# A change to a kernel

A Trainium2 kernel in raw Bass. Each change is traced through the code before it is run; then its result is given, and at the end why.

## The inputs

From the reference program:

~~~python
kernel_name = 'mk_gps_d1_gnn_r8_9af66a'
~~~

The reference program's inputs, by name, type and shape:

~~~text
x: float32 [12500, 256]
src: int32 [200000]
dst: int32 [200000]
edge_weight: float32 [200000]
L0_gnn_W_l: float32 [256, 256]
L0_gnn_b_l: float32 [256]
L0_gnn_W_r: float32 [256, 256]
L0_mix_Wq: float32 [256, 256]
L0_mix_Wk: float32 [256, 256]
L0_mix_Wv: float32 [256, 256]
L0_mix_Wm: float32 [256, 256]
L0_mix_W1: float32 [512, 512]
L0_mix_W2: float32 [512, 256]
L0_mix_g1: float32 [256]
L0_mix_b1: float32 [256]
L0_mix_g2: float32 [256]
L0_mix_b2: float32 [256]
L0_ffn_attention_mask: float32 [8, 1, 1, 512]
L0_ffn_wr: float32 [256, 1]
L0_ffn_br: float32 [1]
L0_ffn_w1: float32 [256, 1024]
L0_ffn_b1: float32 [1024]
L0_ffn_w2: float32 [1024, 256]
L0_ffn_b2: float32 [256]
~~~

## The kernel

This version passes the check below. Parts that the changes do not touch are left out, as marked.

~~~python
import numpy as np
import concourse.bass as bass
from concourse import mybir
from contextlib import ExitStack
f32 = mybir.dt.float32
f16 = mybir.dt.float16
f32r = mybir.dt.float32r
i32 = mybir.dt.int32
ALU = mybir.AluOpType
ACT = mybir.ActivationFunctionType
AX = mybir.AxisListType
P = 128
N, D, E = 12500, 256, 200000
NBLK = -(-N // P)
NPAD = NBLK * P
LASTROWS = N - (NBLK - 1) * P
NSUP = NBLK // 2
SB = 2 * P
TPG = 4
GE = TPG * P
KG, MG = 2, 6
NG = NSUP * (KG + MG)
RING = 6
FULLG, RESTE = E // GE, E % GE
CH = -(-NG // P)
# ... lines 26 to 28 left out
DH = D // HEADS
# ... lines 30 to 36 left out
NDIG = 32 // DIGIT
CAND = (1 << DIGIT) - 1
FSTEPS = -(-NSEL // 2)
# ... lines 40 to 45 stand in the diff
assert NBLK % 2 == 0 and NSEL % 2 == 1 and NBLK % BPB == 0 and NG * GE >= E and NG <= CH * P
assert 0 < LASTC < P and KG * 3 == RING and MG == RING
def past(i, k):
    return not isinstance(i, int) or i >= k
def steps(eng, body, n, unroll, tail=0):
    for i in range(min(unroll, n)):
        body(i, i, 0)
    end = (n - tail) // unroll
    if end > 1:
        with eng.Fori(1, end) as j:
            for s in range(unroll):
                body(j * unroll + s, s, j)
    for i in range(max(end, 1) * unroll, n):
        body(i, i % unroll, i // unroll)
def alone(eng, stood):
    eng.sem_inc(stood, 1)
class Chain:
    def __init__(self, eng, sem):
        self.eng, self.sem, self.base, self.n = eng, sem, 0, 0
    def at(self, base):
        self.base, self.n = base, 0
    def link(self, ins):
        self.n += 1
        ins.then_inc(self.sem, 1)
        self.eng.wait_ge(self.sem, self.base + self.n)
def build(nc, x, src, dst, W_l, b_l, W_r, Wq, Wk, Wv, Wm, W1, W2, g1, b1, g2, b2, wr, br, w1, fb1, w2, fb2, out):
    ds = bass.ds
    ctx = ExitStack()
    with ctx:
        def sb(name, shape, dt=f32):
            return ctx.enter_context(nc.sbuf_tensor(name, shape, dt))
        def sem(name):
            return ctx.enter_context(nc.semaphore(name))
        xtab = nc.dram_tensor("xtab", (NPAD, 2 * D), f16, kind="Internal").ap()
        bounds_d = nc.dram_tensor("bounds_d", (CH * P, 2), i32, kind="Internal").ap()
# ... lines 81 to 84 left out
        def rows(t, i, n=2):
            return t.rearrange("(b p) c -> p b c", p=P)[:, ds(i, n) if not isinstance(i, int) else slice(i, i + n), :]
        def turned(t, i):
            return t[ds(i, 1) if not isinstance(i, int) else slice(i, i + 1), :, :].rearrange("o p c -> p (o c)")
        def flat(v):
            return v.rearrange("p a b -> p (a b)")
        with nc.sbuf_tensor("agg", [P, NBLK, AGW], f32) as agg:
            pass
        def ln_sent(eng, n):
            for k in range(LNT):
                if len(range(k, n, LNT)):
                    eng.wait_ge(ln_out[k], 16 * len(range(k, n, LNT)))
        split_raw = sb("split_raw", [P, NBLK, AGW], f32r)
        gath_raw = sb("gath_raw", [P, RING * TPG * GROW // 2])
        gath = gath_raw[:, :].bitcast(f16).rearrange("p (s c) -> p s c", c=GROW)
# ... lines 100 to 106 left out
        dstF = sb("dstF", [P, NG, TPG])
        srcI = sb("srcI", [P, NG, TPG], i32)
        rstd = sb("rstd", [P, NBLK])
        nmr = sb("nmr", [P, NBLK])
        res_s = sb("res_s", [P, NBLK])
        res_b = sb("res_b", [P, NBLK])
        wtok = sb("wtok", [P, NBLK])
# ... lines 114 to 121 left out
        fb1_s = sb("fb1_s", [P, HF // P])
        ident = sb("ident", [P, P])
        ones = sb("ones", [P, P])
# ... lines 125 to 135 stand in the diff
        rcnt = sb("rcnt", [P, NBLK])
        small_i = sb("small_i", [P, 2 * CH], i32)
# ... lines 138 to 144 stand in the diff
        def part(base, a, shape):
            n = int(np.prod(shape))
            v = base[:, a:a + n]
            if len(shape) == 2:
                v = v.rearrange("p (a b) -> p a b", a=shape[0])
            if len(shape) == 3:
                v = v.rearrange("p (a b c) -> p a b c", a=shape[0], b=shape[1])
# ... lines 152 to 158 stand in the diff
        cst = sem("cst")
        stood = sem("stood")
        wts_in = sem("wts_in")
# ... lines 162 to 172 left out
        bnd_in = sem("bnd_in")
# ... lines 174 to 189 left out
        seg_done = sem("seg_done")
        seg_added = sem("seg_added")
        grp_used = sem("grp_used")
# ... lines 193 to 198 stand in the diff
        k_xnT = sem("k_xnT")
        k_kv_ps = sem("k_kv_ps")
        k_q_ps = sem("k_q_ps")
# ... lines 202 to 265 left out
        allsums = agg[:, :, :].rearrange("p b c -> p (b c)")
        ln_x = [part(allsums, m * BPB * D, (BPB, D)) for m in range(NBATCH)]
        ln_t = [gath_raw[:, s * BPB * D:(s + 1) * BPB * D].bitcast(f16).rearrange("p (b c) -> p b c", c=2 * D)
                for s in range(LNT)]
        ln_ve, ln_rc = (small[:, a:a + BPB] for a in (32, 56))
        ln_st, ln_mv = ([t[:, 2 * k:2 * k + 2, :] for k in range(2)] for t in (stats, mv))
        ln_ng, ln_v2, ln_c2, ln_f2, ln_b2, ln_g2 = ([small[:, a + 2 * k:a + 2 * k + 2] for k in range(2)]
                                                    for a in (4, 0, 8, 16, 24, 48))
        kx = [part(work, 512 * s, (2, D)) for s in range(3)]
        kxn = part(work, 1536, (2, D))
        kxT = [part(work, 2048 + 512 * s, (2, SB)) for s in range(3)]
        kmin = part(work, 3584, (2, D))
        kk_s = part(work, 4096, (2, D))
        vaug = part(work, 4608, (2, 2, P + 1))
        qmin = part(work, 5136, (2, SB))
        qout = [part(work, 5648 + 512 * s, (2, SB)) for s in range(3)]
        mx = [part(work, 512 * s, (2, D)) for s in range(2)]
        mxT = [part(work, 1024 + 512 * s, (2, SB)) for s in range(2)]
        mq = [part(work, 2048 + 512 * s, (2, SB)) for s in range(2)]
        mmsgT = part(work, 3072, (2, SB))
        mynT = part(work, 3584, (2, SB))
        mmsg = myn = part(work, 4096, (2, D))
        mh1 = part(work, 4608, (4, SB))
        mr = [part(work, 5632 + 512 * s, (2, D)) for s in range(2)]
        gr = [part(work, 512 * s, (2, D)) for s in range(4)]
        gxT = [w1_s[:, s, :].rearrange("p (a b) -> p a b", a=2) for s in range(4)]
        gma = [part(work, 2048 + 512 * s, (2, D)) for s in range(2)]
# ... lines 293 to 299 stand in the diff
        s_pos, s_q = (pool2[:, 128 * k:128 * k + NBLK].bitcast(i32) for k in (5, 6))
        s_sum = [pool2[:, 128 * k:128 * k + NBLK] for k in (7, 8)]
        s_prefix, s_add, s_m1 = (pool2[:, 1152 + k:1153 + k].bitcast(i32) for k in range(3))
        s_count = pool2[:, 1160:1161]
        sel_idx = pool2[:, 1168:1168 + NSEL].bitcast(i32)
        s_digit = pool2[:, 1280:1281 + CAND].bitcast(i32)
        s_cand, s_m, s_f = (pool2[:, 1312 + 32 * k:1312 + 32 * k + CAND].bitcast(i32) for k in range(3))
        s_step, s_counts, s_got = (pool2[:, 1408 + 32 * k:1408 + 32 * k + CAND] for k in range(3))
        s_junks = part(pool2, 18432, (CAND, NBLK))
        s_oh = [part(pool2, 15360 + 512 * k, (512,)).bitcast(f16)[:, 0:BPB * P].rearrange("p (b m) -> p b m", b=BPB)
                for k in range(2)]
        s_pc = [part(pool2, 16384 + 512 * k, (512,)).bitcast(f16)[:, 0:2 * BPB * NSEL].rearrange("p (b m) -> p b m", b=BPB)
                for k in range(2)]
        s_is = [part(pool2, 17408 + 512 * k, (BPB, NSEL)) for k in range(2)]
        fstg = [pool2[:, 1760 + 2 * k:1762 + 2 * k].bitcast(i32) for k in range(FSLOTS)]
# ... lines 315 to 322 left out
        fh_h = part(pool2r, 16384, (HF // P, SB))
        fw1_h = part(pool2r, 20480, (2, HF))
        fw2_h = part(pool2r, 20480 + 2 * HF, (HF // P, D))
# ... lines 326 to 341 stand in the diff
            g = KG * NSUP + t
            return g % RING, g // RING + i
        key_loads = [(wq_s[:, :, :], Wq.rearrange("(k p) n -> p k n", p=P)),
                     (wkv_s[:, :, 0:D], Wk.rearrange("(k p) n -> p k n", p=P)),
                     (wkv_s[:, :, D:2 * D], Wv.rearrange("(k p) n -> p k n", p=P))]
        later_loads = [(wm_s[:, :, :], Wm.rearrange("(k p) n -> p k n", p=P)),
                       (w1_s[:, :, :], W1.rearrange("(k p) n -> p k n", p=P)),
                       (w2_s[:, :, :], W2.rearrange("(k p) n -> p k n", p=P)),
                       (bl_s[:, :], b_l.unsqueeze(0).to_broadcast([P, D])),
                       (g2_s[:, :], g2.unsqueeze(0).to_broadcast([P, D])),
                       (b2_s[:, :], b2.unsqueeze(0).to_broadcast([P, D])),
                       (fb2_s[:, :], fb2.unsqueeze(0).to_broadcast([P, D])),
                       (wr_s[:, :], wr.rearrange("d o -> o d").to_broadcast([P, D])),
                       (br_s[:, :], br.unsqueeze(0).to_broadcast([P, 1])),
# ... lines 356 to 358 left out
        def bcast(v, n, w=D):
            return v.unsqueeze(1).to_broadcast([P, n, w])
        block = ctx.enter_context(nc.Block())
        @block.sync
        def _(e):
# ... lines 364 to 370 left out
            for a, t in ((0, src), (1, dst)):
                e.dma_start(edges_i[:, a, 0:CH - 1, :],
                            t[0:(CH - 1) * P * GE].rearrange("(c p e) -> p c e", p=P, e=GE)).then_inc(edges_in, 16)
            e.wait_ge(edges_pad, 2)
            o = (CH - 1) * P * GE
            for a, t in ((0, src), (1, dst)):
                e.dma_start(edges_i[0:LASTC, a, CH - 1, :],
                            t[o:FULLG * GE].rearrange("(p e) -> p e", e=GE)).then_inc(edges_in, 16)
                e.dma_start(edges_i[LASTC:LASTC + 1, a, CH - 1, 0:RESTE],
                            t[FULLG * GE:E].rearrange("(p e) -> p e", p=1)).then_inc(edges_in, 16)
# ... lines 381 to 390 left out
            e.dma_start(bounds_d.rearrange("(c p) k -> p c k", p=P),
                        small_i[:, 0:2 * CH].rearrange("p (c k) -> p c k", k=2)).then_inc(bnd_out, 16)
            e.wait_ge(tr_ps, 2 * CH + 2)
# ... lines 394 to 400 stand in the diff
            def k_io(i, s, j):
                if not (isinstance(i, int) and i >= NSUP - 2):
                    if past(i, 1):
# ... lines 404 to 421 left out
            def m_io(i, s, j):
                if not (isinstance(i, int) and i == NSUP - 1):
# ... lines 424 to 430 left out
                if not (isinstance(i, int) and i == NSUP - 1):
# ... lines 432 to 449 left out
            def g_io(i, s, j):
                if not (isinstance(i, int) and i >= NSUP - 3):
# ... lines 452 to 466 left out
        def _(e):
# ... lines 468 to 472 left out
            e.affine_select(out=ident[:, :], in_=ident[:, :], compare_op=ALU.not_equal, fill=1.0,
                            base=0, pattern=[[-1, P]], channel_multiplier=1).then_inc(cst, 1)
            e.affine_select(out=tri[:, :], in_=ones[:, :], compare_op=ALU.is_gt, fill=0.0,
                            base=0, pattern=[[1, P]], channel_multiplier=-1).then_inc(cst, 1)
            hm = headm[:, :].rearrange("p (h d) -> p h d", d=DH)
            e.affine_select(out=hm, in_=ones[:, :].rearrange("p (h d) -> p h d", d=DH), compare_op=ALU.is_ge, fill=0.0,
                            base=0, pattern=[[-DH, P // DH], [0, DH]], channel_multiplier=1).then_inc(cst, 1)
            e.wait_ge(cst, 5)
            e.affine_select(out=hm, in_=hm, compare_op=ALU.is_ge, fill=0.0,
                            base=DH - 1, pattern=[[DH, P // DH], [0, DH]], channel_multiplier=-1).then_inc(cst, 1)
            e.affine_select(out=lastvalid[:, :], in_=ones[:, 0:1], compare_op=ALU.is_gt, fill=0.0,
# ... lines 484 to 490 stand in the diff
            e.wait_ge(edges_in, 96)
            for a in range(2):
                e.tensor_copy(edges_f[:, a, :, :], edges_i[:, a, :, :]).then_inc(edges_cast, 1)
            for m in range(NBATCH):
                e.wait_ge(ln_lo, m + 1)
                end = (m + 1) * BPB * D if m < NBATCH - 1 else NBLK * AGW
                e.memset(allsums[:, m * BPB * D:end], 0.0).then_inc(agg_zero, 1)
            e.wait_ge(src_ev, CH)
            ln_sent(e, NBATCH)
            e.memset(gath[:, :, 2 * D:2 * D + 1], 1.0).then_inc(ones_set, 1)
            for g in range(NG):
                s = g % RING
                if g >= RING:
# ... lines 504 to 509 stand in the diff
                    ).then_inc(rows_in[s], 16)
            e.wait_ge(s_idx, 1)
            for s in range(2):
                e.wait_ge(ff_out[s], 32 * len(range(s, NSUP, 2)))
            def f_gather(i, s, n):
                c = sel_idx[:, ds(2 * i, n)] if not isinstance(i, int) else sel_idx[:, 2 * i:2 * i + n]
                e.tensor_copy(fstg[s][:, 0:n], c).then_inc(fstage[s], 1)
            def f_io(i, s, j):
                n = 1 if isinstance(i, int) and i == FSTEPS - 1 else 2
# ... lines 519 to 540 left out
        @block.vector
        def _(e):
            v = nc.vector
# ... lines 544 to 551 stand in the diff
                for k in range(BPB):
                    last = v.bn_stats(stats[:, k, :], ln_x[m][:, k, :])
                own.link(last)
# ... lines 555 to 558 left out
                own.link(v.tensor_scalar(ln_ve, mv[:, :, 1], LN_EPS, None, ALU.add))
                e.sem_inc(ln_ve_set, 1)
# ... lines 561 to 563 left out
                v.scalar_tensor_tensor(out=nmr[:, c], in0=mv[:, :, 0], scalar=-1.0, in1=rstd[:, c],
                                       op0=ALU.mult, op1=ALU.mult).then_inc(ln_tab, 1)
            def ln_low(m):
                e.wait_ge(ln_hi, m + 1)
                t = ln_t[m % LNT]
                v.tensor_tensor(t[:, :, D:2 * D], ln_x[m], t[:, :, 0:D], ALU.subtract).then_inc(ln_lo, 1)
            def dst_chunk(c):
                n = min(P, NG - c * P)
                e.wait_ge(tr_ps, CH + c + 1)
                v.tensor_copy(dstF[:, c * P:c * P + n, :],
                              bank((CH + c) % 8, (TPG, P)).rearrange("p t g -> p g t")[:, 0:n, :]).then_inc(tr_ev, 1)
# ... lines 575 to 579 left out
            lo_hi = small[:, 48:48 + 2 * CH].rearrange("p (c k) -> p c k", k=2)
# ... lines 581 to 584 left out
            v.tensor_copy(small_i[:, 0:2 * CH], small[:, 48:48 + 2 * CH]).then_inc(bnd_whole, 1)
# ... lines 586 to 594 left out
            v.tensor_scalar(res_s[:, :], rstd[:, :], 2.0, 1.0, ALU.mult, ALU.add).then_inc(res_set, 1)
            v.tensor_scalar(res_b[:, :], nmr[:, :], 2.0, None, ALU.mult).then_inc(res_set, 1)
            e.wait_ge(bnd_found, 2)
            v.memset(vaug[:, :, :, P:P + 1], 1.0).then_inc(k_ones, 1)
            e.wait_ge(cst, 10)
            e.wait_ge(agg_zero, NBATCH)
# ... lines 601 to 642 stand in the diff
                v.scalar_tensor_tensor(out=kk_s, in0=bank(BC), scalar=0.0, in1=kmin,
                                       op0=ALU.max, op1=ALU.add).then_inc(k_K, 1)
                e.wait_ge(k_q_ps, i + 1)
                v.tensor_scalar(qmin, bank(BB), 0.0, None, ALU.min).then_inc(k_qmin, 1)
                e.wait_ge(k_qexp, i + 1)
                if past(i, 3):
                    e.wait_ge(q_out[s], 16 * j)
                v.scalar_tensor_tensor(out=qout[s], in0=bank(BB), scalar=0.0, in1=qmin,
# ... lines 651 to 656 stand in the diff
                                       op0=ALU.mult, op1=ALU.mult)
                last = v.tensor_copy(small[:, 42 + c:43 + c], ps[:, BE, c * (P + 1) + P:(c + 1) * (P + 1)])
            last.then_inc(kvbd_set, 1)
            e.wait_ge(kvbd_set, 1)
            for c in range(2):
                last = v.tensor_scalar(kshd[:, c, :], headm[:, :].rearrange("p (h d) -> p h d", d=DH)[:, :, 0],
                                       small[:, 42 + c:43 + c], None, ALU.mult)
            last.then_inc(kvbd_set, 1)
            def norm_stats(src, k, var_sem, base):
                own.at(base)
# ... lines 667 to 673 left out
                v.tensor_scalar(ln_ng[k], ln_mv[k][:, :, 0], -1.0, None, ALU.mult)
                own.link(v.tensor_scalar(ln_v2[k], ln_mv[k][:, :, 1], LN_EPS, None, ALU.add))
                v.reciprocal(ln_c2[k], ln_v2[k]).then_inc(var_sem, 1)
            own_m = 3 * NBATCH
            def m_end(i, s, ch):
                e.wait_ge(m_n2, i + 1)
                own.at(ch)
                h2 = bank(BF)
                own.link(v.tensor_tensor(h2, h2, bcast(g2_s[:, :], 2), ALU.mult))
                own.link(v.tensor_tensor(h2, h2, bcast(b2_s[:, :], 2), ALU.add))
                e.wait_ge(m_xs, i + 1)
# ... lines 685 to 693 stand in the diff
                    ch = ch + 3
                e.wait_ge(m_nd_ps, i + 1)
                own.at(ch)
                own.link(v.tensor_scalar(mden[:, :], ps[:, BC, 0:2 * HEADS], ATT_EPS, 1.0 / N, ALU.add, ALU.mult))
                own.link(v.reciprocal(mden[:, :], mden[:, :]))
# ... lines 699 to 715 stand in the diff
                e.wait_ge(m_h2_ps, i + 1)
                norm_stats(bank(BF), 1, m_v2, ch)
# ... lines 718 to 725 stand in the diff
            own.link(v.reciprocal(rcnt[:, :], rcnt[:, :]))
            for s in range(2):
                e.wait_ge(r_out[s], 16 * len(range(s, NSUP, 2)))
            own_g = base + 2
            v.memset(small[:, 43:44], 0.0).then_inc(agg_done, 1)
            def g_router(i, s, ch):
# ... lines 732 to 734 left out
                for u in range(2):
                    last = v.tensor_tensor_reduce(out=gs[:, u, :], in0=gff[s][:, u, 0:D], in1=wr_s[:, :], scale=1.0,
                                                  scalar=0.0, op0=ALU.mult, op1=ALU.add,
                                                  accum_out=small[:, 44 + u:45 + u])
                last.then_inc(own_dve, 1)
                e.wait_ge(own_dve, ch + 1)
                v.tensor_scalar(wtok[:, ds(2 * i, 2)], small[:, 44:46], br_s[:, 0:1], None, ALU.add).then_inc(g_w, 1)
            def g_body(i, s, j):
# ... lines 743 to 747 left out
                own.link(v.tensor_tensor(gs, bank(BB + s), bcast(bl_s[:, :], 2), ALU.add))
                if past(i, 2):
                    e.wait_ge(g_base, i - 1)
                v.scalar_tensor_tensor(out=gx1[s], in0=gs, scalar=0.0, in1=gr[s4],
                                       op0=ALU.max, op1=ALU.add).then_inc(g_s, 1)
# ... lines 753 to 760 left out
            lastw = wtok[:, NBLK - 1:NBLK]
            own.link(v.tensor_scalar(small[:, 0:1], lastvalid[:, :], 1.0, 3.4e38, ALU.subtract, ALU.mult))
            own.link(v.tensor_tensor(lastw, lastw, lastvalid[:, :], ALU.mult))
            own.link(v.tensor_tensor(lastw, lastw, small[:, 0:1], ALU.add))
            own.link(v.memset(s_prefix, 0))
            own.link(v.tensor_copy(s_digit, iotaf[:, 0:CAND + 1]))
# ... lines 767 to 772 left out
            def key_digit(i, s, j):
                own.at(s0 + 9 * i)
                own.link(v.tensor_tensor(s_cand, s_digit[:, 1:CAND + 1], s_prefix.to_broadcast([P, CAND]), ALU.bitwise_or))
                floats(s_f, s_m, s_cand)
                v.tensor_tensor(s_step, s_digit[:, 1:CAND + 1], s_digit[:, 0:CAND], ALU.subtract)
                for k in range(CAND):
                    last = v.tensor_scalar(s_junks[:, k, :], wtok[:, :], s_f[:, k:k + 1].bitcast(f32), None, ALU.is_ge, ALU.add,
# ... lines 780 to 782 left out
                own.link(v.scalar_tensor_tensor(out=s_got, in0=ps[:, BA, 0:CAND], scalar=float(KK), in1=s_step,
                                                op0=ALU.is_ge, op1=ALU.mult))
                own.link(v.tensor_reduce(s_count, s_got, AX.X, ALU.add))
# ... lines 786 to 793 left out
            own.link(v.tensor_reduce(s_count, s_gt, AX.X, ALU.add))
            v.tensor_scalar(s_eq, wtok[:, :], thr, None, ALU.is_equal).then_inc(s_cnt, 1)
            def ranks(n):
                e.wait_ge(s_tot, n)
                own.link(v.memset(s_sum[0][:, 0:1], 0.0))
                own.link(v.tensor_copy(s_sum[0][:, 1:NBLK], ps[:, BC, 0:NBLK - 1]))
                k, a = 1, 0
                while k < NBLK:
                    v.tensor_copy(s_sum[1 - a][:, 0:k], s_sum[a][:, 0:k])
                    own.link(v.tensor_tensor(s_sum[1 - a][:, k:NBLK], s_sum[a][:, k:NBLK],
                                             s_sum[a][:, 0:NBLK - k], ALU.add))
                    k, a = 2 * k, 1 - a
                own.link(v.tensor_tensor(s_rank, s_sum[a][:, 0:NBLK], ps[:, BB, 0:NBLK], ALU.add))
            ranks(NDIG + 1)
            own.link(v.tensor_scalar(small[:, 0:1], ps[:, BA, 0:1], -1.0, float(KK), ALU.mult, ALU.add))
            own.link(v.tensor_scalar(s_rank, s_rank, small[:, 0:1], None, ALU.is_lt))
            own.link(v.tensor_tensor(s_eq, s_eq, s_rank, ALU.mult))
            v.tensor_tensor(s_eq, s_eq, s_gt, ALU.add).then_inc(s_cnt, 1)
# ... lines 812 to 817 left out
            own.link(v.scalar_tensor_tensor(out=s_rank, in0=s_rank, scalar=1.0, in1=s_eq, op0=ALU.add, op1=ALU.mult))
            own.link(v.tensor_scalar(s_rank, s_rank, 1.0, None, ALU.subtract))
            def place_blocks(c, s, j):
                if past(c, 2):
                    e.wait_ge(s_mm, c - 1)
                b = (lambda t: (t[:, ds(c * BPB, BPB)] if not isinstance(c, int) else t[:, c * BPB:c * BPB + BPB]).unsqueeze(2))
                v.tensor_tensor(s_oh[s], bcast(iotaf[:, :], BPB, P), b(s_rank).to_broadcast([P, BPB, P]), ALU.is_equal)
                v.tensor_tensor(s_is[s], bcast(iotaf[:, 0:NSEL], BPB, NSEL), b(s_colf).to_broadcast([P, BPB, NSEL]),
                                ALU.is_equal).then_inc(own_dve, 1)
                e.wait_ge(own_dve, s_own + 1 + c)
                v.tensor_scalar(s_pc[s][:, :, 0:NSEL], s_is[s], pcol[:, 0:1], None, ALU.mult)
                v.tensor_tensor(s_pc[s][:, :, NSEL:2 * NSEL], s_is[s], b(iotaf).to_broadcast([P, BPB, NSEL]),
                                ALU.mult).then_inc(s_a, 1)
            s_own = own.base + own.n
# ... lines 832 to 834 left out
            own.link(v.tensor_scalar(s_sum[0][:, 0:NSEL], ps[:, BD, NSEL:2 * NSEL], float(P), None, ALU.mult))
            v.tensor_tensor(sel_idx, s_sum[0][:, 0:NSEL], ps[:, BD, 0:NSEL], ALU.add).then_inc(s_idx, 1)
            e.wait_ge(f_wh, 2)
            v.tensor_tensor(fw1_l, fw1_s, fw1_h.bitcast(f32), ALU.subtract).then_inc(f_wl, 1)
            v.tensor_tensor(fw2_l, fw2_s, fw2_h.bitcast(f32), ALU.subtract).then_inc(f_wl, 1)
            def f_low_x(i, s):
# ... lines 841 to 843 left out
                v.tensor_tensor(f_xl[s], bank(BA), f_xh[s].bitcast(f32), ALU.subtract).then_inc(f_xT, 1)
            f_low_x(0, 0)
            def f_body(i, s, j):
                n = 1 if isinstance(i, int) and i == FSTEPS - 1 else 2
                for h in range(4):
                    e.wait_ge(f_hh, 4 * i + h + 1)
                    c = slice(2 * h, 2 * h + 2)
                    v.tensor_tensor(fh_l[:, c, :], fh[:, c, :], fh_h[:, c, :].bitcast(f32), ALU.subtract).then_inc(f_h, 1)
                if not (isinstance(i, int) and i == FSTEPS - 1):
# ... lines 853 to 856 left out
                for u in range(n):
                    last = v.tensor_tensor_reduce(out=f_junk[:, u, :], in0=frow[s][:, u, 0:D], in1=wr_s[:, :], scale=1.0,
                                                  scalar=0.0, op0=ALU.mult, op1=ALU.add,
                                                  accum_out=small[:, 44 + u:45 + u])
                last.then_inc(f_w, 1)
                e.wait_ge(f_w, 2 * i + 1)
                v.tensor_scalar(small[:, 46:46 + n], small[:, 44:44 + n], br_s[:, 0:1], None, ALU.add).then_inc(f_w, 1)
                e.wait_ge(f_y_ps, i + 1)
                v.tensor_tensor(f_junk[:, 0:n, :], bank(BF)[:, 0:n, :], bcast(fb2_s[:, :], n), ALU.add).then_inc(f_yb, 1)
# ... lines 866 to 869 left out
                for u in range(n):
                    last = v.scalar_tensor_tensor(out=fo[s][:, u, :], in0=f_junk[:, u, :], scalar=small[:, 46 + u:47 + u],
# ... lines 872 to 875 left out
        def _(e):
            a = nc.scalar
            own = Chain(e, own_act)
            def src_chunk(c):
                n = min(P, NG - c * P)
                e.wait_ge(tr_ps, c + 1)
                a.activation(srcI[:, c * P:c * P + n, :],
                             bank(c % 8, (TPG, P)).rearrange("p t g -> p g t")[:, 0:n, :], ACT.Copy).then_inc(src_ev, 1)
# ... lines 884 to 902 left out
            def xn_of(to, of, i, done):
                for u in range(2):
                    k = 2 * i + u
                    c = slice(k, k + 1) if isinstance(k, int) else ds(k, 1)
# ... lines 907 to 912 left out
            a.activation(kxT[0], bank(BA), ACT.Copy).then_inc(k_xnT, 1)
            def k_body(i, s, j):
                more = not (isinstance(i, int) and i == NSUP - 1)
                s1 = (s + 1) % 3
                if more:
# ... lines 918 to 928 left out
                if not more:
# ... lines 930 to 932 left out
                if more:
# ... lines 934 to 937 left out
                    a.activation(kxT[s1], bank(BA), ACT.Copy).then_inc(k_xnT, 1)
# ... lines 939 to 947 left out
            def m_normed(to, of, k, base, done):
                own.at(base)
# ... lines 950 to 958 left out
            def m_norm2(i, base):
                e.wait_ge(m_v2, i + 1)
                m_normed(bank(BF), bank(BF), 1, base, m_n2)
            def m_body(i, s, j):
# ... lines 963 to 978 left out
                for u in range(2):
                    k = 2 * i + u
                    c = slice(k, k + 1) if isinstance(k, int) else ds(k, 1)
# ... lines 982 to 987 left out
            def g_means(i, s):
                for u in range(2):
                    c = ds(2 * i + u, 1) if not isinstance(i, int) else slice(2 * i + u, 2 * i + u + 1)
                    last = a.activation(gma[s][:, u, :], agg[:, c, 0:D], ACT.Copy, scale=rcnt[:, c])
# ... lines 992 to 1003 left out
            def g_body(i, s, j):
                if not (isinstance(i, int) and i >= NSUP - 2):
                    g_turned(i + 2, s)
                if not (isinstance(i, int) and i >= NSUP - 3):
# ... lines 1008 to 1027 left out
            def f_copy(i, s):
# ... lines 1029 to 1031 left out
                a.activation(f_xh[s], bank(BA), ACT.Copy).then_inc(f_xT_h, 1)
# ... lines 1033 to 1036 left out
            def f_body(i, s, j):
# ... lines 1038 to 1046 left out
                if not (isinstance(i, int) and i == FSTEPS - 1):
                    f_copy(i + 1, (s + 1) % FSLOTS)
            steps(e, f_body, FSTEPS, FSLOTS, 2)
        @block.tensor
        def _(e):
# ... lines 1052 to 1057 stand in the diff
                for q in range(TPG):
                    last = t.transpose(bank(k % 8, (TPG, P))[:, q, :], edges_f[:, k // CH, k % CH, q * P:(q + 1) * P],
                                       ident[:, :])
# ... lines 1061 to 1070 left out
            e.wait_ge(tr_ev, CH + 2)
            def transposes(b, of):
                for u in range(2):
# ... lines 1074 to 1095 stand in the diff
                     skip_group_check=True)
            e.wait_ge(k_xn, 1)
            transposes(BA, kxn).then_inc(k_xT_ps, 1)
            def k_sums(i, end):
                e.wait_ge(k_K, i + 1)
                e.wait_ge(k_v, i + 1)
                for u in range(2):
                    for c in range(2):
                        last = t.matmul(ps[:, BE, c * (P + 1):(c + 1) * (P + 1)], kk_s[:, u, c * P:(c + 1) * P],
                                        vaug[:, u, c, :], start=False, stop=end and u == 1 and c == 1,
                                        skip_group_check=True)
                last.then_inc(k_acc, 1)
            def k_body(i, s, j):
                more = not (isinstance(i, int) and i == NSUP - 1)
# ... lines 1110 to 1115 left out
                        for c in range(2):
                            last = t.matmul(bank(BC + b)[:, u, :], kxT[s][:, c, u * P:(u + 1) * P],
                                            wkv_s[:, c, b * D:(b + 1) * D], start=c == 0, stop=c == 1)
# ... lines 1119 to 1125 stand in the diff
                    transposes(BA, kxn).then_inc(k_xT_ps, 1)
                if past(i, 1):
                    e.wait_ge(k_Q, i)
                for o_ in range(2):
# ... lines 1130 to 1133 left out
                seg(*k_place(s, j, 1), *spans[1])
# ... lines 1135 to 1147 left out
            def m_mlp_out(i):
# ... lines 1149 to 1151 left out
                for u in range(2):
                    for c in range(4):
                        last = t.matmul(bank(BF)[:, u, :], mh1[:, c, u * P:(u + 1) * P], w2_s[:, c, :],
                                        start=c == 0, stop=c == 3)
                last.then_inc(m_h2_ps, 1)
            def m_body(i, s, j):
# ... lines 1158 to 1161 left out
                for u in range(2):
                    for c in range(2):
                        q = mq[s][:, c, u * P:(u + 1) * P]
                        t.matmul(bank(BB)[:, u, c * P:(c + 1) * P], q, kvbd[:, c, :], start=True, stop=True)
                        h = (2 * u + c) * HPC
# ... lines 1167 to 1177 stand in the diff
                e.wait_ge(m_msg, i + 1)
                transposes(BB, mmsg).then_inc(m_msgT_ps, 1)
                seg(*m_place(i, 2), *spans[2])
# ... lines 1181 to 1186 left out
                seg(*m_place(i, 3), *spans[3])
                if past(i, 1):
                    m_mlp_out(i - 1)
                seg(*m_place(i, 4), *spans[4])
                e.wait_ge(m_yn, i + 1)
                transposes(BB, myn).then_inc(m_yT_ps, 1)
                seg(*m_place(i, 5), *spans[5])
# ... lines 1194 to 1203 left out
            def g_linear(i, s4, j):
# ... lines 1205 to 1208 left out
                for u in range(2):
                    for of, w in ((gxT[s4], wrT), (gaT[s], wlT)):
                        if w is wlT and u == 0:
                            e.wait_ge(g_aT, i + 1)
                        for c in range(2):
                            last = t.matmul(bank(BB + s)[:, u, :], of[:, c, u * P:(u + 1) * P], w[:, c, :],
                                            start=w is wrT and c == 0, stop=w is wlT and c == 1)
# ... lines 1216 to 1219 left out
            def g_body(i, s, j):
                if not (isinstance(i, int) and i >= NSUP - 2):
# ... lines 1222 to 1224 left out
            def total(i, s, j):
                e.wait_ge(s_cnt, i + 1)
                t.matmul(ps[:, BA, 0:CAND], ones[:, :], s_counts, start=True, stop=True).then_inc(s_tot, 1)
            steps(e, total, NDIG, 2)
            for n in (NDIG, NDIG + 1):
                e.wait_ge(s_cnt, n + 1)
                if n == NDIG:
                    t.matmul(ps[:, BA, 0:1], ones[:, :], s_count, start=True, stop=True)
                t.matmul(ps[:, BB, 0:NBLK], tri[:, :], s_eq, start=True, stop=True)
                t.matmul(ps[:, BC, 0:NBLK], ones[:, :], s_eq, start=True, stop=True).then_inc(s_tot, 1)
            def place_blocks(c, s, j):
                e.wait_ge(s_a, c + 1)
                for k in range(BPB):
                    last = t.matmul(ps[:, BD, 0:2 * NSEL], s_oh[s][:, k, :], s_pc[s][:, k, :],
                                    start=isinstance(c, int) and c == 0 and k == 0,
                                    stop=isinstance(c, int) and c == NBATCH - 1 and k == BPB - 1, skip_group_check=True)
# ... lines 1241 to 1243 left out
            def f_T(i, s, j, n):
# ... lines 1245 to 1247 left out
                for u in range(n):
                    for c in range(2):
                        last = t.transpose(bank(BA)[:, c, u * P:(u + 1) * P], frow[s][:, u, c * P:(c + 1) * P],
# ... lines 1251 to 1258 left out
            def f_body(i, s, j):
                end = isinstance(i, int) and i == FSTEPS - 1
                n = 1 if end else 2
# ... lines 1262 to 1272 left out
                if not end:
                    k = 1 if isinstance(i, int) and i == FSTEPS - 2 else 2
# ... lines 1275 to 1277 left out
                for u in range(n):
                    for c in range(HF // P):
                        if u == 0 and c % 2 == 0:
                            e.wait_ge(f_h, 4 * i + c // 2 + 1)
                        last = split_products(bank(BF)[:, u, :], [h_[:, c, u * P:(u + 1) * P] for h_ in (fh_h, fh_l)],
# ... lines 1283 to 1290 left out
def kernel(**inputs):
# ... lines 1292 to 1295 left out
    for name, key in _INS.items():
        a = np.ascontiguousarray(inputs[key])
        if name == "x":
            padded = np.zeros((NPAD, D), a.dtype)
            padded[:N] = a
            a = padded
        arrays[f"{name}_in"] = a
        args[name] = nc.dram_tensor(f"{name}_in", a.shape, mybir.dt.from_np(a.dtype), kind="ExternalInput").ap()
# ... lines 1304 to 1307 left out
~~~

## The check

Each version is built for the chip and then run in the instruction-level simulator with its race detector on. The run must end, and the outputs must be finite and agree with the reference within bounds. A version can fail by a data race, a semaphore race, a deadlock, NaN or inf, wrong values, a read of memory that it has not written, or a refusal by the build. The simulator fills memory that was never written with NaN and refuses most reads of bytes that still belong to an earlier tile.

## Change 1, to the kernel above

~~~diff
--- before.py
+++ after.py
@@ -40,6 +40,8 @@
 FSLOTS = 3
 BPB = 7
 LNS, LNT = 4, 3
+OHN = 4
+GPAD = (NG * GE - E) // P
 NBATCH = NBLK // BPB
 GROW = 2 * D + 4
 AGW = D + 1
@@ -125,11 +127,12 @@
         tri = sb("tri", [P, P])
         headm = sb("headm", [P, P])
         iotaf = sb("iotaf", [P, P])
-        blkbase = sb("blkbase", [P, NBLK])
+        blkbase = sb("blkbase", [P, NBLK + 1])
         pcol = sb("pcol", [P, 1])
+        nought = sb("nought", [P, 1])
         lastvalid = sb("lastvalid", [P, 1])
-        onehot = sb("onehot", [P, 2, TPG, P], f16)
-        bnd = sb("bnd", [1, 2 * NG], i32)
+        onehot = sb("onehot", [P, OHN, TPG, P], f16)
+        bnd = sb("bnd", [1, NG, 3], i32)
         kvbd = sb("kvbd", [P, 2, P])
         kshd = sb("kshd", [P, 2, HPC])
         mden = sb("mden", [P, 2 * HEADS])
@@ -138,7 +141,7 @@
         stats = sb("stats", [P, BPB, 6])
         mv = sb("mv", [P, BPB, 2])
         small = sb("small", [P, 64])
-        work = sb("work", [P, 7680])
+        work = sb("work", [P, 7184])
         edges_i = work[:, 0:2 * CH * GE].bitcast(i32).rearrange("p (a c e) -> p a c e", a=2, c=CH)
         edges_f = work[:, 0:2 * CH * GE].rearrange("p (a c e) -> p a c e", a=2, c=CH)
         wlr_n = work[:, 2 * CH * GE:2 * CH * GE + 4 * D].rearrange("p (a n) -> p a n", n=D)
@@ -152,7 +155,7 @@
             return v
         ps = ctx.enter_context(nc.psum_tensor("ps", [P, 8, 512], f32))
         BA, BB, BC, BD, BE, BF, BG = range(7)
-        IOTA_AT = 384
+        USED_AT = 300
         G_T = (BA, BD)
         def bank(b, shape=(2, 256)):
             return part(ps[:, b, :], 0, shape)
@@ -193,6 +196,9 @@
         rows_in = [sem(f"rows_in{i}") for i in range(RING)]
         ones_set = sem("ones_set")
         iota_ps = sem("iota_ps")
+        bnd_step = sem("bnd_step")
+        sum_read = sem("sum_read")
+        bnd_tab = sem("bnd_tab")
         k_x_in = [sem(f"k_x_in{i}") for i in range(3)]
         k_xn = sem("k_xn")
         k_xT_ps = sem("k_xT_ps")
@@ -293,7 +299,10 @@
         gaT = [part(work, 3072 + 512 * s, (2, SB)) for s in range(2)]
         gx1 = [part(work, 4096 + 512 * s, (2, D)) for s in range(2)]
         gff = [part(work, 5120 + 1024 * s, (2, 2 * D)) for s in range(2)]
-        gs = part(work, 7168, (2, D))
+        gs = onehot[:, :, :, :].rearrange("p k t m -> p (k t m)").bitcast(f32)[:, 0:2 * D].rearrange("p (a b) -> p a b", a=2)
+        raw_i = work[0:1, 3584:3584 + 2 * NG].bitcast(i32)
+        raw_f = work[0:1, 5648:5648 + 2 * NG].rearrange("o (g k) -> o g k", k=2)
+        raw_c, raw_n = (work[0:1, a:a + NG - 1] for a in (6480, 5136))
         pool2 = agg[:, :, :].rearrange("p b c -> p (b c)")
         pool2r = split_raw[:, :, :].rearrange("p b c -> p (b c)")
         s_gt, s_eq, s_rank, s_colf = (pool2[:, 128 * k:128 * k + NBLK] for k in range(4))
@@ -326,16 +335,13 @@
         fh_l = part(pool2r, 8192, (HF // P, SB))
         fw1_l = part(pool2r, 10752, (2, HF))
         fw2_l = part(pool2r, 10752 + 2 * HF, (HF // P, D))
-        def seg_values(eng, etype, g0, n, prev):
-            a = 2 * g0 - (1 if prev else 0)
-            k = 2 * n + (1 if prev else 0)
-            ap = bnd[0:1, a:a + k] if isinstance(g0, int) else bnd[0:1, ds(a, k)]
+        def seg_values(eng, etype, g0, n):
+            table = bnd[0:1, :, :].rearrange("o g k -> o (g k)")
+            ap = table[0:1, 3 * g0:3 * g0 + 3 * n] if isinstance(g0, int) else table[0:1, ds(g0 * 3, 3 * n)]
             _, v = nc.values_load_multi_w_load_instructions(
-                ap, engines=[etype], min_val=0, max_val=NBLK - 1,
+                ap, engines=[etype], min_val=0, max_val=NBLK,
                 skip_runtime_bounds_check_because="block numbers of node numbers below NPAD")
-            v = list(v)
-            before = v.pop(0) if prev else None
-            return before, [(v[2 * t], v[2 * t + 1]) for t in range(n)]
+            return [tuple(v[3 * t:3 * t + 3]) for t in range(n)]
         def k_place(s, j, t):
             return KG * s + t, j
         def m_place(i, t):
@@ -394,7 +400,7 @@
             for i in range(2):
                 e.dma_start(kx[i], rows(x, 2 * i)).then_inc(k_x_in[i], 16)
             e.wait_ge(bnd_out, 16)
-            e.dma_start(bnd[0:1, :], bounds_d[0:NG, :].rearrange("(o g) k -> o (g k)", o=1)).then_inc(bnd_in, 16)
+            e.dma_start(raw_i, bounds_d[0:NG, :].rearrange("(o g) k -> o (g k)", o=1)).then_inc(bnd_in, 16)
             with nc.allow_non_contiguous_dma("a few hundred biases"):
                 for to, of in later_loads:
                     e.dma_start(to, of).then_inc(wts_in, 16)
@@ -484,7 +490,7 @@
                             base=LASTROWS, pattern=[[0, 1]], channel_multiplier=-1).then_inc(cst, 1)
             e.iota(iotaf[:, :], pattern=[[1, P]], base=0, channel_multiplier=0,
                    allow_small_or_imprecise_dtypes=True).then_inc(cst, 1)
-            e.iota(blkbase[:, :], pattern=[[P, NBLK]], base=0, channel_multiplier=0,
+            e.iota(blkbase[:, :], pattern=[[P, NBLK + 1]], base=0, channel_multiplier=0,
                    allow_small_or_imprecise_dtypes=True).then_inc(cst, 1)
             e.iota(pcol[:, :], pattern=[[0, 1]], base=0, channel_multiplier=1,
                    allow_small_or_imprecise_dtypes=True).then_inc(cst, 1)
@@ -504,6 +510,8 @@
                     e.wait_ge(grp_used, g - RING + 1)
                     alone(e, stood)
                 for t in range(TPG):
+                    if g * TPG + t >= NG * TPG - GPAD:
+                        continue
                     e.indirect_dma_start(
                         out=gath[:, TPG * s + t, 0:2 * D], out_offset=None, in_=xtab[:, :],
                         in_offset=bass.IndirectOffsetOnAxis(ap=srcI[:, g, t:t + 1], axis=0)
@@ -544,8 +552,11 @@
             own = Chain(e, own_dve)
             pair = e.alloc_register("dve_pair")
             e.reg_mov(pair, 0)
-            v.memset(small[:, 40:41], 0.0).then_inc(seg_added, 2)
-            v.memset(small[:, 41:42], 0.0).then_inc(seg_done, 2)
+            full = e.alloc_register("dve_full")
+            e.reg_mov(full, 0)
+            held = e.alloc_register("dve_held")
+            e.reg_mov(held, 0)
+            v.memset(nought[:, :], 0.0).then_inc(seg_done, OHN)
             def ln_stats(m):
                 own.at(3 * m)
                 e.wait_ge(ln_x_in[m % LNS], 16 * (m // LNS) + 16)
@@ -601,42 +612,60 @@
             e.wait_ge(bnd_in, 16)
             e.wait_ge(tr_ev, CH)
             for k in range(2):
-                v.tensor_copy(ps[:, BG + k, IOTA_AT:IOTA_AT + P], iotaf[:, :]).then_inc(iota_ps, 1)
-            e.wait_ge(iota_ps, 2)
+                v.memset(ps[:, BG + k, 0:AGW], 0.0).then_inc(seg_added, 1)
+            v.tensor_copy(ps[:, BF, 0:P], iotaf[:, :]).then_inc(iota_ps, 1)
+            e.wait_ge(iota_ps, 1)
+            tab = Chain(e, bnd_step)
+            tab.link(v.tensor_copy(raw_f.rearrange("o g k -> o (g k)"), raw_i))
+            lo, hi = (raw_f[:, :, k] for k in range(2))
+            tab.link(v.tensor_tensor(raw_c, lo[:, 1:NG], hi[:, 0:NG - 1], ALU.is_ge))
+            tab.link(v.scalar_tensor_tensor(out=raw_n, in0=hi[:, 0:NG - 1], scalar=1.0, in1=lo[:, 1:NG],
+                                            op0=ALU.add, op1=ALU.subtract))
+            tab.link(v.tensor_tensor(raw_n, raw_n, raw_c, ALU.mult))
+            tab.link(v.tensor_tensor(bnd[:, 1:NG, 1], raw_n, lo[:, 1:NG], ALU.add))
+            tab.link(v.scalar_tensor_tensor(out=raw_n, in0=hi[:, 0:NG - 1], scalar=float(NBLK), in1=raw_c,
+                                            op0=ALU.subtract, op1=ALU.mult))
+            tab.link(v.tensor_scalar(bnd[:, 1:NG, 0], raw_n, float(NBLK), None, ALU.add))
+            tab.link(v.tensor_copy(bnd[:, 0:1, 0], lo[:, 0:1]))
+            tab.link(v.tensor_scalar(bnd[:, 0:1, 1], lo[:, 0:1], 1.0, None, ALU.add))
+            tab.link(v.tensor_scalar(bnd[:, :, 2], hi, 1.0, None, ALU.add))
+            e.sem_inc(bnd_tab, 1)
             dsts = dstF[:, :, :].rearrange("p g t -> p (g t)")
             onehots = onehot[:, :, :, :].rearrange("p k t m -> p (k t) m")
-            def one_hot(g, b, p):
+            def one_hot(g, b, p, columns):
                 e.wait_ge(seg_done, p + 1)
                 c = dsts[:, g * TPG:(g + 1) * TPG] if isinstance(g, int) else dsts[:, ds(g * TPG, TPG)]
                 shape = [P, TPG, P]
-                v.scalar_tensor_tensor(out=onehots[:, ds(p % 2 * TPG, TPG), :],
-                                       in0=ps[:, ds(BG + p % 2, 1), IOTA_AT:IOTA_AT + P].to_broadcast(shape),
+                v.scalar_tensor_tensor(out=onehots[:, ds(p % OHN * TPG, TPG), :],
+                                       in0=ps[:, columns:columns + 1, 0:P].to_broadcast(shape),
                                        scalar=blkbase[:, ds(b, 1)], in1=c.unsqueeze(2).to_broadcast(shape),
                                        op0=ALU.add, op1=ALU.is_equal).then_inc(oh_ready, 1)
-            def add_before(b, p):
-                e.wait_ge(seg_done, p + 2)
-                v.tensor_tensor(agg[:, ds(b, 1), :], agg[:, ds(b, 1), :],
-                                ps[:, ds(BG + (p + 1) % 2, 1), 0:AGW], ALU.add).then_inc(seg_added, 1)
-            def seg(g, before, first, last):
+            def add_full(p):
+                b, k = e.snap(held), e.snap(full)
+                e.wait_ge(seg_done, p + OHN)
+                own_sum = ps[:, ds(BG + k % 2, 1), 0:AGW]
+                v.tensor_tensor(agg[:, ds(b, 1), :], agg[:, ds(b, 1), :], own_sum, ALU.add).then_inc(sum_read, 1)
+                e.wait_ge(sum_read, k + 1)
+                v.tensor_scalar(own_sum, nought[:, :].unsqueeze(1).to_broadcast([P, 1, AGW]), 1.0, None, ALU.mult).then_inc(seg_added, 1)
+                e.reg_add(full, full, 1)
+            def seg(g, columns, first, more, end):
                 p = e.snap(pair)
-                one_hot(g, first, p)
-                if before is not None:
-                    add_before(before, p)
-                    e.wait_ge(seg_added, p + 2)
-                    e.sem_inc(grp_used, 1)
+                one_hot(g, first, p, columns)
                 e.reg_add(pair, pair, 1)
-                with e.If(first < last):
-                    with e.Fori(first + 1, last + 1) as b:
+                with e.If(more < end):
+                    with e.Fori(more, end) as b:
                         q = e.snap(pair)
-                        one_hot(g, b, q)
-                        add_before(b - 1, q)
+                        one_hot(g, b, q, columns)
+                        add_full(q)
+                        e.reg_mov(held, b)
                         e.reg_add(pair, pair, 1)
+            e.reg_mov(held, seg_values(e, mybir.EngineType.DVE, 0, 1)[0][0])
             def k_body(i, s, j):
-                before, spans = seg_values(e, mybir.EngineType.DVE, KG * i, KG, past(i, 1))
-                seg(KG * i, before, *spans[0])
+                spans = seg_values(e, mybir.EngineType.DVE, KG * i, KG)
+                seg(KG * i, BF, *spans[0])
                 e.wait_ge(k_kv_ps, i + 1)
                 v.tensor_scalar(kmin, bank(BC), 0.0, None, ALU.min).then_inc(k_kmin, 1)
-                seg(KG * i + 1, spans[0][1], *spans[1])
+                seg(KG * i + 1, BF, *spans[1])
                 e.wait_ge(k_kexp, i + 1)
                 if past(i, 1):
                     e.wait_ge(k_acc, i)
@@ -651,6 +680,8 @@
                                        op0=ALU.max, op1=ALU.add).then_inc(k_Q, 1)
             steps(e, k_body, NSUP, 3)
             e.wait_ge(k_acc, NSUP)
+            v.tensor_copy(ps[:, BA, 0:P], iotaf[:, :]).then_inc(iota_ps, 1)
+            e.wait_ge(iota_ps, 2)
             for c in range(2):
                 a = ps[:, BE, c * (P + 1):c * (P + 1) + P]
                 v.scalar_tensor_tensor(out=kvbd[:, c, :], in0=a, scalar=1.0 / N, in1=headm[:, :],
@@ -685,9 +716,9 @@
                 v.tensor_tensor(mr[s], h2, mr[s], ALU.add).then_inc(m_r, 1)
             def m_body(i, s, j):
                 g0 = KG * NSUP + MG * i
-                before, spans = seg_values(e, mybir.EngineType.DVE, g0, MG, True)
+                spans = seg_values(e, mybir.EngineType.DVE, g0, MG)
                 ch = own_m + 10 * i - (10 if past(i, 2) else 5 if past(i, 1) else 0)
-                seg(g0, before, *spans[0])
+                seg(g0, BA, *spans[0])
                 if past(i, 2):
                     e.wait_ge(m_h2_ps, i - 1)
                     norm_stats(bank(BF), 1, m_v2, ch)
@@ -699,17 +730,17 @@
                 heads = (lambda t: t.rearrange("p u (h d) -> p (u h) d", d=DH))
                 v.tensor_tensor(heads(mmsg), heads(bank(BB)),
                                 mden[:, :].unsqueeze(2).to_broadcast([P, 2 * HEADS, DH]), ALU.mult).then_inc(m_msg, 1)
-                seg(g0 + 1, spans[0][1], *spans[1])
+                seg(g0 + 1, BA, *spans[1])
                 ch = ch + 2
                 if past(i, 2):
                     m_end(i - 2, s, ch)
                     ch = ch + 2
                 for t in range(2, 4):
-                    seg(g0 + t, spans[t - 1][1], *spans[t])
+                    seg(g0 + t, BA, *spans[t])
                 e.wait_ge(m_y_ps, i + 1)
                 norm_stats(bank(BC), 0, m_v1, ch)
                 for t in range(4, MG):
-                    seg(g0 + t, spans[t - 1][1], *spans[t])
+                    seg(g0 + t, BA, *spans[t])
             steps(e, m_body, NSUP, 2)
             ch = own_m + 10 * NSUP - 10
             for i in (NSUP - 2, NSUP - 1):
@@ -718,8 +749,10 @@
                 m_end(i, i % 2, ch + 3)
                 ch = ch + 5
             p = e.snap(pair)
-            add_before(NBLK - 1, p)
-            e.wait_ge(seg_added, p + 2)
+            e.wait_ge(grp_used, NG)
+            add_full(p)
+            k = e.snap(full)
+            e.wait_ge(seg_added, k + 2)
             base = own_m + 10 * NSUP
             own.at(base)
             own.link(v.tensor_scalar(rcnt[:, :], agg[:, :, D], 1.0, None, ALU.max))
@@ -1052,6 +1085,8 @@
             t = nc.tensor
             pair = e.alloc_register("pe_pair")
             e.reg_mov(pair, 0)
+            full, behind = e.alloc_register("pe_full"), e.alloc_register("pe_behind")
+            e.reg_mov(full, 0)
             e.wait_ge(cst, 3)
             e.wait_ge(edges_cast, 2)
             for k in range(2 * CH):
@@ -1074,22 +1109,31 @@
                     for c in range(2):
                         last = t.transpose(bank(b)[:, c, u * P:(u + 1) * P], of[:, u, c * P:(c + 1) * P], ident[:, :])
                 return last
-            def seg(slot, use, first, last_b):
-                with e.Fori(first, last_b + 1):
-                    p = e.snap(pair)
-                    e.wait_ge(rows_in[slot], 16 * TPG * use + 16 * TPG)
+            def seg(slot, use, first, more, end):
+                padded = max(0, (use * RING + slot + 1) * TPG - (NG * TPG - GPAD)) if isinstance(use, int) else 0
+                landed = 16 * TPG * use + 16 * (TPG - min(TPG, padded))
+                with e.Fori(more, end + 1):
+                    p, k = e.snap(pair), e.snap(full)
+                    e.wait_ge(rows_in[slot], landed)
                     e.wait_ge(oh_ready, p + 1)
-                    e.wait_ge(seg_added, p + 1)
+                    e.wait_ge(seg_added, k + 1)
                     for q in range(TPG):
-                        oh = onehot[:, ds(p % 2, 1), q, :]
-                        k = TPG * slot + q
-                        t.matmul(ps[:, ds(BG + p % 2, 1), 0:D], oh, gath[:, k, 0:D], start=q == 0, stop=False,
+                        oh = onehot[:, ds(p % OHN, 1), q, :]
+                        r = TPG * slot + q
+                        t.matmul(ps[:, ds(BG + k % 2, 1), 0:D], oh, gath[:, r, 0:D], start=False, stop=False,
                                  skip_group_check=True)
-                        last = t.matmul(ps[:, ds(BG + p % 2, 1), 0:AGW], oh, gath[:, k, D:2 * D + 1], start=False,
+                        last = t.matmul(ps[:, ds(BG + k % 2, 1), 0:AGW], oh, gath[:, r, D:2 * D + 1], start=False,
                                         stop=q == TPG - 1, skip_group_check=True)
                     last.then_inc(seg_done, 1)
                     e.reg_add(pair, pair, 1)
-            e.wait_ge(bnd_in, 16)
+                    e.reg_add(full, full, 1)
+                e.reg_add(behind, full, -1)
+                e.reg_alu(full, behind, 0, op=ALU.max)
+                one = gath[:, TPG * slot, 2 * D:2 * D + 1]
+                k = e.snap(full)
+                t.matmul(ps[0:1, ds(BG + k % 2, 1), USED_AT:USED_AT + 1], one, one, start=False, stop=True,
+                         skip_group_check=True).then_inc(grp_used, 1)
+            e.wait_ge(bnd_tab, 1)
             e.wait_ge(ones_set, 1)
             e.wait_ge(agg_zero, NBATCH)
             t.matmul(ps[:, BE, 0:2 * (P + 1)], agg[:, 0, 0:P], agg[:, 1:3, 0:P + 1], start=True, stop=False,
@@ -1119,7 +1163,7 @@
                 last.then_inc(k_kv_ps, 1)
                 if past(i, 1):
                     k_sums(i - 1, False)
-                _, spans = seg_values(e, mybir.EngineType.PE, KG * i, KG, False)
+                spans = seg_values(e, mybir.EngineType.PE, KG * i, KG)
                 seg(*k_place(s, j, 0), *spans[0])
                 if more:
                     e.wait_ge(k_xn, i + 2)
@@ -1167,11 +1211,11 @@
                         last = t.matmul(ps[:, BC, h:h + HPC], q, kshd[:, c, :], start=True, stop=True)
                 last.then_inc(m_nd_ps, 1)
                 g0 = KG * NSUP + MG * i
-                _, spans = seg_values(e, mybir.EngineType.PE, g0, 1, False)
+                spans = seg_values(e, mybir.EngineType.PE, g0, 1)
                 seg(*m_place(i, 0), *spans[0])
                 if past(i, 1):
                     m_hidden(i - 1, 1 - s, j - 1 + s, 0)
-                spans += seg_values(e, mybir.EngineType.PE, g0 + 1, MG - 1, False)[1]
+                spans += seg_values(e, mybir.EngineType.PE, g0 + 1, MG - 1)
                 seg(*m_place(i, 1), *spans[1])
                 if past(i, 1):
                     m_hidden(i - 1, 1 - s, j - 1 + s, 1)
~~~

### Trace

1. Hunks in order.
   - Constants: OHN=4, GPAD=(200704-200000)//128=5.
   - Tables: blkbase gains a column, `nought` is new, onehot goes from 2 to 4 slots, and bnd becomes [1, 392, 3].
   - work shrinks from 7680 to 7184. USED_AT=300 replaces IOTA_AT.
   - Semaphores bnd_step, sum_read and bnd_tab are new.
   - gs moves into onehot. raw_i, raw_f, raw_c and raw_n alias work.
   - seg_values returns triples. The bounds DMA goes to raw_i.
   - The blkbase iota is widened. Gathers of pure padding tiles are skipped.
   - DVE: seg_done starts at 4, banks BG and BG+1 are zeroed, iota moves to BF and later BA, the table is computed, and `add_full` replaces `add_before`.
   - The tail waits on grp_used.
   - PE: sums stay open across groups in bank BG+k%2, all matmuls use start=False, and a one-column matmul increments grp_used.

2. Sizes: NBLK=98, NSUP=49, NG=392, CH=4. Every printed old use of work ends by 7184 once gs leaves: qout ends at 5648+1536=7184, gff at 7168, mr at 6656. Per partition, onehot adds 2048 B, bnd 1568 B, blkbase and nought a few, and work gives back 1984 B. Growth is about 1.6 KiB. The full total cannot be formed because many allocations are left out.

3. raw_i covers work 3584..4368, on top of edges_f (to 4096) and wlr_n (4096..5120). Could the DMA overwrite live data? The sync queue waits `tr_ps, 2*CH + 2` and then `bnd_out, 16` first, so the transposes that read those bytes have completed. kxT ends at 3584, so ACT's early copies miss raw_i. raw_n (5136..5527), raw_f (5648..6432) and raw_c (6480..6871) lie under qmin and qout, which DVE writes only after the table. No overlap stands.

4. Table arithmetic. With c = (lo[g] >= hi[g-1]), entry 0 is c ? hi[g-1] : 98, entry 1 is c ? hi[g-1]+1 : lo[g], and entry 2 is hi[g]+1. Group 0 gets lo, lo+1, hi+1. raw_n is rewritten in place, but each `tab.link` waits for its own increment, ten in all. DVE's loads come after the last link, and PE waits `bnd_tab, 1`. The maximum 98 fits blkbase's 99 columns; 98*128=12544 matches no node below NPAD, so that one-hot is zero.

5. Do pair counts agree? DVE makes one one_hot plus end-more in the loop. PE runs `Fori(more, end + 1)`, which is end-more+1 trips. With c=1, hi[g]>=hi[g-1] gives at least one; with c=0, end>more. The counts match, including a group wholly inside the open block (one pair).

6. One-hot slots. seg_done starts at 4. one_hot p waits p+1: pairs 0 to 3 go at once, and pair 4 needs pair 0 finished, which frees slot 0. In general pair p-4 is done before slot p%4 is overwritten.

7. Sum banks. PE's full starts at 0. In a group of three pairs they use k=0,1,2; afterwards full is 3, then max(2,0)=2, so the next group's first pair continues bank BG. DVE's add_full(q) waits seg_done q+4, meaning pairs 0..q-1 are complete, and reads bank full%2 while PE may be in the other one. PE at k=2 waits seg_added>=3: two memsets plus the clear of sum 0. At k=0 it needs only the first memset, which is bank BG. A same-bank collision is excluded.

8. Could the grp_used matmul collide with DVE's read? It targets the bank still open after the decrement. DVE reads that bank only after the next group's first pair signals, and that pair follows on PE; the Trainium skill's TensorE page says matmuls start and complete in program order. After the last group DVE waits `grp_used, NG` explicitly, then add_full(p).

9. Are start=False sums right? The Trainium skill's PSUM page gives memset 0 with no first_mm as a valid idiom: overwrite where the bit is clear, add onto zero where it is set. DVE's later zero writes leave the bits set, so accumulation starts from zero. The matmul over 0:256 and the one over 0:257 of the first tile both obey this. Column 300 lies outside 0:257 and is never read, so its growing sum is harmless.

10. WAR within add_full: the add into agg increments sum_read, DVE waits k+1, then zeroes the bank. `nought` is covered by the seg_done wait, whose starting 4 it supplied. The agg add takes one PSUM input, and the clear reads SBUF only. held starts at lo[0], becomes b after each flush, and equals hi of the previous group when c=0. The last block is flushed at the tail, and seg_added k+2 is exactly met.

11. Iota banks. BF (5) held dst chunk 1, which DVE evacuated before `tr_ev, CH`; printed k-phase banks are BA to BE. PE writes BF as h2 only in later m trips, after oh_ready counts past every k-phase one_hot. BA is rewritten after `k_acc, NSUP`, by which time ACT's last copy of it was needed. Printed m-phase code uses BB, BC and BF; m_hidden's banks are left out.

12. Skipped gathers: tiles from 1563 up, i.e. group 390 tile 3 and all of 391. E fills 320 of group 390, that is tiles 0, 1 and half of 2, so exactly five tiles are all padding. Group 390 is slot 0, use 65: padded=1564-1563=1 and landed asks for three. Group 391 is slot 1: padded=5, capped at 4, and landed equals the earlier total. Trip 48 is outside the Fori (23 loop trips, then i=48), so `use` is an int. The stale rows are finite earlier rows, and padding edges name no counted node as far as printed.

13. Gather reuse: g waits grp_used g-5, now incremented by PE after the slot's readers, once per group. Does DVE form a cycle with PE? DVE's only wait on a pair is for earlier pairs, weaker than the old wait at each group start. PE's seg_added need is satisfied by a flush issued before the needed one-hot. No cycle appears.

14. gs overlays onehot slots 0 and 1. Its printed writers and readers are DVE instructions after grp_used reached NG, so PE's reads are over.

15. Register use rises: DVE loads 18 values per m trip (13 before), PE 3 then 15. The Trainium skill does not say how many registers an engine has. This and the SBUF total are the remaining build risks. `ds(b, 1)` from snap(held) is also without a stated range.

16. Weighing: no ordering, value or count fault follows from the printed lines. The riskiest access is DVE's zeroing of a reused sum bank against PE's start=False matmuls, closed by `e.wait_ge(seg_added, k + 1)`. The forecast is a pass, with residual risk in the build.

Verdict before the run: it passes the check (chance of passing: 75 in 100).

### Result

The version passed the check. It also gave the right result on a Trainium2 chip.

## Why change 1 passed

A near version failed with a data race:

~~~text
PsumBankConflict: PSUM bank conflict (core 0): DVE READ(ps) and the earlier PE WRITE(ps) both use PSUM bank 6, partitions 0-31, and nothing orders them: the earlier instruction is PE instruction #809 and engine DVE is only synchronized with PE instructions through #800.
Prior Instruction I-14633 :  PE Matmult out=[dt.float32@ps_set+3372:[[4096, 1], [1, 1]]] in=[dt.float16@gath_raw_set+6704:[[12384, 128], [1, 1]], dt.float16@gath_raw_set+6704:[[12384, 128], [1, 1]]] start_tensor_calc=True stop_tensor_calc=True tile_size=(128, 32) tile_position=(0, 0)  update:S[grp_used]++1
[cut]
~~~

From that version to this one:

~~~diff
--- before.py
+++ after.py
@@ -512,5 +512,4 @@
                 for t in range(TPG):
                     if g * TPG + t >= NG * TPG - GPAD:
-                        e.sem_inc(rows_in[s], 16)
                         continue
                     e.indirect_dma_start(
@@ -751,4 +750,5 @@
                 ch = ch + 5
             p = e.snap(pair)
+            e.wait_ge(grp_used, NG)
             add_full(p)
             k = e.snap(full)
@@ -1111,7 +1111,9 @@
                 return last
             def seg(slot, use, first, more, end):
+                padded = max(0, (use * RING + slot + 1) * TPG - (NG * TPG - GPAD)) if isinstance(use, int) else 0
+                landed = 16 * TPG * use + 16 * (TPG - min(TPG, padded))
                 with e.Fori(more, end + 1):
                     p, k = e.snap(pair), e.snap(full)
-                    e.wait_ge(rows_in[slot], 16 * TPG * use + 16 * TPG)
+                    e.wait_ge(rows_in[slot], landed)
                     e.wait_ge(oh_ready, p + 1)
                     e.wait_ge(seg_added, k + 1)
@@ -1129,5 +1131,6 @@
                 e.reg_alu(full, behind, 0, op=ALU.max)
                 one = gath[:, TPG * slot, 2 * D:2 * D + 1]
-                t.matmul(ps[0:1, BG, USED_AT:USED_AT + 1], one, one, start=True, stop=True,
+                k = e.snap(full)
+                t.matmul(ps[0:1, ds(BG + k % 2, 1), USED_AT:USED_AT + 1], one, one, start=False, stop=True,
                          skip_group_check=True).then_inc(grp_used, 1)
             e.wait_ge(bnd_tab, 1)
~~~

The weak place is the per-group marker matmul on PE that increments `grp_used`, because it writes PSUM while DVE flushes sums. PE works in bank `BG + k % 2`; DVE reads the closed sum in the other bank. Of these two banks, and without a wait on `grp_used` before each flush, the marker must therefore land in the bank of the sum still open.

The passing lines `k = e.snap(full)` and `ds(BG + k % 2, 1)`, taken after `full` is stepped back by one, do that. DVE flushes that bank only in a later group, behind the `seg_done` of a pair that follows the marker on PE. The final flush has no next pair, so `e.wait_ge(grp_used, NG)` covers it.

The near version wrote the marker to fixed `BG`. Its address agrees: 3372 = 6 × 512 + 300. When an even sum is flushed after PE has moved on to bank 7, such a marker still hits bank 6; the message says DVE was synchronized only through #800, not #809. The message does not name the DVE instruction: likely an `add_full` read, inside a group or at the tail, where the near version also lacked the wait.

The near marker also had `start=True`. By the Trainium skill's PSUM page, that clears the bank's bits in the written quadrant, so a sum open there would be overwritten. The rule on unordered sharing of a bank comes from the message and that page.

The trace in hindsight. The forecast was right. Step 8 decided it: the marker "targets the bank still open after the decrement", and DVE reads that bank after the next group's first pair or after `grp_used, NG`. Step 9 covers `start=False`. Step 16 ranked the zeroing of a reused bank as the riskiest access; the near run broke at the marker instead, which step 8 had closed. Recounted and holding: ten links, 18 and 13 loaded values, tile 1563, 23 loop trips. Step 11 rested on m_hidden's banks and step 12 on the padding edges' node numbers, both left out; step 15 left registers and space open. The pass settles these for this build and its inputs, and the chip run separately gave the right result.

To carry over. When a bookkeeping matmul is added beside double-buffered PSUM sums, check which bank it writes at each parity, whether its start flag clears bits of an open sum, and what orders it before the last flush.
